# Expert block narrowed from 256 to 192 slots, with the hidden activation's high and low parts packed for the second expert product

A Trainium2 kernel in raw Bass, reviewed for correctness before it was run.

## The reference

~~~python
import numpy as np
import jax
import jax.numpy as jnp
def _softmax(x, axis=-1):
    return jax.nn.softmax(x, axis=axis)
def _gelu(x):
    return jax.nn.gelu(x, approximate=True)
def _silu(x):
    return jax.nn.silu(x)
def _sigmoid(x):
    return jax.nn.sigmoid(x)
def _layernorm(x, axis=-1, eps=1e-05):
    m = jnp.mean(x, axis=axis, keepdims=True)
    v = jnp.var(x, axis=axis, keepdims=True)
    return (x - m) / jnp.sqrt(v + eps)
def _scatter_add(tgt, idx, src, axis=0):
    return tgt.at[idx].add(src)
def _segment_sum(src, seg, n):
    return jax.ops.segment_sum(src, seg, n)
kernel_name = 'mk_perceiver_d1_seqx_r2_ca53b5'
def setup_inputs(seed: int=0):
    np.random.seed(seed)
    _w = jnp.asarray
    def _rec_inputs():
        import jax
        import jax.numpy as jnp
        _rk = jax.random.key(seed)
        x = 7.22e-05 + 1 * jax.random.normal(jax.random.fold_in(_rk, 1), (8, 64, 512), jnp.float32)
        _lenS = 64 - jax.random.randint(jax.random.fold_in(_rk, 7), (8,), 0, max(1, 64 // 4) + 1, jnp.int32)
        _lenS2 = 1601 - jax.random.randint(jax.random.fold_in(_rk, 8), (8,), 0, max(1, 1601 // 4) + 1, jnp.int32)
        _ctx_1024P = jax.random.normal(jax.random.fold_in(_rk, 11), (8, 16, 512), jnp.float32)
        _ctx_1024c = jax.random.dirichlet(jax.random.fold_in(_rk, 511), 0.3 * jnp.ones((16,), jnp.float32), (8, 1601))
        _ctx_1024t = jnp.einsum('bsk,bkd->bsd', _ctx_1024c, _ctx_1024P)
        _ctx_1024t = _ctx_1024t * jax.lax.rsqrt(jnp.mean(jnp.square(_ctx_1024t)) + 1e-12) * 0.953939
        ctx_1024 = 4.13588e-05 + 0.999923 * (_ctx_1024t + 0.3 * jax.random.normal(jax.random.fold_in(_rk, 611), (8, 1601, 512), jnp.float32))
        _validS = jnp.arange(64)[None, :] < _lenS[:, None]
        _validS2 = jnp.arange(1601)[None, :] < _lenS2[:, None]
        _causal = jnp.tril(jnp.ones((64, 64), dtype=bool))
        mask_BxS2_ik0 = jnp.where(jnp.broadcast_to(_validS2[:, :], (8, 1601)), 0, 1).astype(jnp.int32)
        return (x, ctx_1024, mask_BxS2_ik0)
    x, ctx_1024, mask_BxS2_ik0 = _rec_inputs()
    def _L0_xattn_setup():
        import jax, jax.numpy as jnp
        import numpy as np
        B, LQ, LK, D = (4, 1024, 1024, 512)
        H = 16
        HD = D // H
        def _split_heads(x):
            b, l, _ = x.shape
            return x.reshape(b, l, H, HD).transpose(0, 2, 1, 3)
        key = jax.random.key(seed)
        ks = jax.random.split(key, 10)
        s = 0.02
        return {'hidden_states': jax.random.normal(ks[0], (B, LQ, D), jnp.float32), 'context': jax.random.normal(ks[1], (B, LK, D), jnp.float32), 'attention_mask': jax.random.randint(ks[2], (B, LK), 0, 2, jnp.int32), 'q_w': jax.random.normal(ks[3], (D, D), jnp.float32) * s, 'q_b': jnp.zeros((D,), jnp.float32), 'k_w': jax.random.normal(ks[4], (D, D), jnp.float32) * s, 'k_b': jnp.zeros((D,), jnp.float32), 'v_w': jax.random.normal(ks[5], (D, D), jnp.float32) * s, 'v_b': jnp.zeros((D,), jnp.float32)}
    _L0_xattn_all = _L0_xattn_setup()
    _L0_xattn_in = {k: v for k, v in _L0_xattn_all.items() if k in ('q_w', 'q_b', 'k_w', 'k_b', 'v_w', 'v_b')}
    del _L0_xattn_all
    def _L0_attn_setup():
        import jax, jax.numpy as jnp
        import numpy as np
        import math
        HIDDEN = 512
        NUM_LAYERS = 24
        INIT_RANGE = 0.02
        key = jax.random.key(seed)
        k1, k2 = jax.random.split(key)
        B, S, H = (4, 2048, HIDDEN)
        hidden_states = jax.random.normal(k1, (B, S, H), dtype=jnp.float32)
        std = INIT_RANGE / math.sqrt(2.0 * NUM_LAYERS * H)
        W_q = jax.random.normal(k2, (H, H), dtype=jnp.float32) * std
        return {'hidden_states': hidden_states, 'W_q': W_q}
    _L0_attn_all = _L0_attn_setup()
    _L0_attn_in = {k: v for k, v in _L0_attn_all.items() if k in ('W_q',)}
    del _L0_attn_all
    def _L0_ffn_setup():
        import jax, jax.numpy as jnp
        import numpy as np
        D_MODEL = 512
        D_FF = 2048
        NUM_EXPERTS = 8
        TOP_K = 2
        B, S = (4, 512)
        key = jax.random.key(seed)
        ks = jax.random.split(key, 8)
        scale_in = 1.0 / np.sqrt(D_MODEL)
        scale_ff = 1.0 / np.sqrt(D_FF)
        return {'x': jax.random.normal(ks[0], (B, S, D_MODEL), dtype=jnp.float32), 'gate_w': jax.random.normal(ks[1], (D_MODEL, NUM_EXPERTS), dtype=jnp.float32) * scale_in, 'gate_b': jnp.zeros((NUM_EXPERTS,), dtype=jnp.float32), 'w1': jax.random.normal(ks[2], (NUM_EXPERTS, D_MODEL, D_FF), dtype=jnp.float32) * scale_in, 'b1': jnp.zeros((NUM_EXPERTS, D_FF), dtype=jnp.float32), 'w2': jax.random.normal(ks[3], (NUM_EXPERTS, D_FF, D_MODEL), dtype=jnp.float32) * scale_ff, 'b2': jnp.zeros((NUM_EXPERTS, D_MODEL), dtype=jnp.float32)}
    _L0_ffn_all = _L0_ffn_setup()
    _L0_ffn_in = {k: v for k, v in _L0_ffn_all.items() if k in ('gate_w', 'gate_b', 'w1', 'b1', 'w2', 'b2')}
    del _L0_ffn_all
    return {'x': x, 'ctx_1024': ctx_1024, 'mask_BxS2_ik0': mask_BxS2_ik0, 'L0_xattn_q_w': _L0_xattn_in['q_w'], 'L0_xattn_q_b': _L0_xattn_in['q_b'], 'L0_xattn_k_w': _L0_xattn_in['k_w'], 'L0_xattn_k_b': _L0_xattn_in['k_b'], 'L0_xattn_v_w': _L0_xattn_in['v_w'], 'L0_xattn_v_b': _L0_xattn_in['v_b'], 'L0_attn_W_q': _L0_attn_in['W_q'], 'L0_ffn_gate_w': _L0_ffn_in['gate_w'], 'L0_ffn_gate_b': _L0_ffn_in['gate_b'], 'L0_ffn_w1': _L0_ffn_in['w1'], 'L0_ffn_b1': _L0_ffn_in['b1'], 'L0_ffn_w2': _L0_ffn_in['w2'], 'L0_ffn_b2': _L0_ffn_in['b2']}
def reference(x, ctx_1024, mask_BxS2_ik0, L0_xattn_q_w, L0_xattn_q_b, L0_xattn_k_w, L0_xattn_k_b, L0_xattn_v_w, L0_xattn_v_b, L0_attn_W_q, L0_ffn_gate_w, L0_ffn_gate_b, L0_ffn_w1, L0_ffn_b1, L0_ffn_w2, L0_ffn_b2):
    import jax
    import jax.numpy as jnp
    def _L0_xattn_ref(hidden_states, context, attention_mask, q_w, q_b, k_w, k_b, v_w, v_b):
        import jax, jax.numpy as jnp
        import numpy as np
        B, LQ, LK, D = (4, 1024, 1024, 512)
        H = 16
        HD = D // H
        def _split_heads(x):
            b, l, _ = x.shape
            return x.reshape(b, l, H, HD).transpose(0, 2, 1, 3)
        q = _split_heads(hidden_states @ q_w.T + q_b)
        k = _split_heads(context @ k_w.T + k_b)
        v = _split_heads(context @ v_w.T + v_b)
        scores = jnp.einsum('bhqd,bhkd->bhqk', q, k) / jnp.sqrt(jnp.float32(HD))
        mask = (attention_mask > 0)[:, None, None, :]
        scores = jnp.where(mask, -jnp.inf, scores)
        probs = jax.nn.softmax(scores, axis=-1)
        ctx = jnp.einsum('bhqk,bhkd->bhqd', probs, v)
        ctx = ctx.transpose(0, 2, 1, 3).reshape(ctx.shape[0], ctx.shape[2], H * HD)
        return ctx
    def _L0_attn_ref(hidden_states, W_q):
        import jax, jax.numpy as jnp
        import numpy as np
        import math
        HIDDEN = 512
        NUM_LAYERS = 24
        INIT_RANGE = 0.02
        q = jnp.einsum('bsh,oh->bso', hidden_states, W_q)
        pre_attn = jnp.einsum('bso,bto->bst', q, hidden_states)
        attention = jnp.einsum('bst,bth->bsh', pre_attn, hidden_states)
        return attention
    def _L0_ffn_ref(x, gate_w, gate_b, w1, b1, w2, b2):
        import jax, jax.numpy as jnp
        import numpy as np
        D_MODEL = 512
        D_FF = 2048
        NUM_EXPERTS = 8
        TOP_K = 2
        B, S = (4, 512)
        b, s, d = x.shape
        xf = x.reshape(-1, d)
        T = xf.shape[0]
        logits = xf @ gate_w + gate_b
        top_v, top_i = jax.lax.top_k(logits, TOP_K)
        top_w = jax.nn.softmax(top_v, axis=-1)
        cw = jnp.zeros((T, NUM_EXPERTS), dtype=x.dtype)
        cw = cw.at[jnp.arange(T)[:, None], top_i].add(top_w)
        out = jnp.zeros_like(xf)
        for e in range(NUM_EXPERTS):
            h = jax.nn.relu(xf @ w1[e] + b1[e])
            y = h @ w2[e] + b2[e]
            out = out + cw[:, e:e + 1] * y
        return out.reshape(b, s, d)
    x = x + _L0_xattn_ref(_layernorm(x, axis=-1), ctx_1024, mask_BxS2_ik0, L0_xattn_q_w, L0_xattn_q_b, L0_xattn_k_w, L0_xattn_k_b, L0_xattn_v_w, L0_xattn_v_b)
    x = x + _L0_attn_ref(_layernorm(x, axis=-1), L0_attn_W_q)
    x = x + _L0_ffn_ref(_layernorm(x, axis=-1), L0_ffn_gate_w, L0_ffn_gate_b, L0_ffn_w1, L0_ffn_b1, L0_ffn_w2, L0_ffn_b2)
    return x
_drawn_inputs = setup_inputs
def setup_inputs(seed=0):
    import zlib
    import numpy as np
    out = dict(_drawn_inputs(seed))
    spreads = {'L0_xattn_q_b': (0.0, 0.289),
     'L0_xattn_k_b': (0.0, 0.8),
     'L0_xattn_v_b': (0.0, 0.1),
     'L0_ffn_gate_b': (0.0, 0.1),
     'L0_ffn_b1': (0.0, 0.1),
     'L0_ffn_b2': (0.0, 0.1)}
    factors = {}
    for name, (base, spread) in spreads.items():
        noise = np.random.default_rng([zlib.crc32(name.encode()), seed]).standard_normal(out[name].shape)
        drawn = base * np.exp(spread * noise) if base else spread * noise
        out[name] = jnp.asarray(drawn.astype(out[name].dtype))
    for name, factor in factors.items():
        out[name] = (out[name] * factor).astype(out[name].dtype)
    return out
~~~

## The kernel before

This version passed the check below.

Parts that the change does not touch are left out, as marked.

~~~python
from contextlib import ExitStack
import concourse.bass as bass
from concourse import mybir
ALU = mybir.AluOpType
ACT = mybir.ActivationFunctionType
AX = mybir.AxisListType
F32 = mybir.dt.float32
F32R = mybir.dt.float32r
BF16 = mybir.dt.bfloat16
I32 = mybir.dt.int32
U32 = mybir.dt.uint32
P = 128
BANK = 512
B, S, D = 8, 64, 512
T = B * S
TT = T // P
C = D // P
LK = 1601
HD = 32
HPC = P // HD
KT = -(-LK // P)
KP = KT * P
KC = 402
NKC = 4
LKP = KC * NKC
CC = KP // NKC
E, F = 8, 2048
NP = F // 512
FC = 4
HB = FC // 2
SLOTS = 256
ST = SLOTS // P
BLOCKS = T // SLOTS
SCALE = float(HD) ** -0.5
EPS = 1e-5
LOWEST = -3.0e38
def steps_of(last):
    steps = []
    for h in range(2):
        v = [("v", h, j) for j in range((KT + 1) // 2)]
        k = [] if h and last else [("k", 1 - h, j) for j in range(2 * NKC)]
        s = [[("s", 4 * h + r, j) for j in range(NKC)] for r in range(4)]
        e = [("e", 4 * h + r, 0) for r in range(4)]
        d = [("d", 2 * h, 0)]
        r = [("r", 2 * h, 0), ("r", 2 * h + 1, 0)]
# ... lines 46 to 55 left out
STEPS = [steps_of(False), steps_of(True)]
ITEMS = [[s for s in steps if s[0] in "vskr"] for steps in STEPS]
KV = [[s for s in items if s[0] in "kv"] for items in ITEMS]
NW = len(ITEMS[0])
NKV = len(KV[0])
FIRST_K = 2 * NKC
NPT = 2 * (KT + 1)
PTD = 3
TPH = KT // 2 + 1
FILLED = (["att0", "att1", "att2", "att3", "b1", "turn0_0", "turn0_1", "q0_0", "q0_1", "turn0_2", "turn0_3",
           "pre0", "pre1", "own0", "own1", "q1_0", "q1_1", "turn1_0", "turn1_1", "pre2", "pre3", "own2", "own3",
           "turn1_2", "turn1_3", "logits", "earlier", "total", "places", "weights", "b2_0", "b2_1", "b2_2", "b2_3"])
COPIED = [n for n in FILLED if n[:4] == "turn" or n[0] == "q" or n == "b1"]
# ... lines 69 to 85 left out
RING = [[s for s in items if not spare(s)] for items in ITEMS]
# ... lines 87 to 97 left out
def layer(nc, x, ctxT, mask, qwT, kwT, vwT, wqT, bias3, gate_w, gate_b, w1, b1, w2, b2, out):
    with ExitStack() as top:
        def sem(name):
            return top.enter_context(nc.semaphore(name))
        def sb(stack, name, shape, dt):
            return stack.enter_context(nc.sbuf_tensor(name, shape, dt))
        work = [top.enter_context(nc.psum_tensor(f"work{i}", [P, BANK], F32)) for i in range(4)]
        ptp = [top.enter_context(nc.psum_tensor(f"ptp{i}", [P, BANK], F32)) for i in range(3)]
        pv = top.enter_context(nc.psum_tensor("pv", [P, BANK], F32))
# ... lines 107 to 134 left out
        with ExitStack() as m:
# ... lines 136 to 153 left out
            iota_s = sb(m, "iota_s", [P, SLOTS], F32)
            slot_id = sb(m, "slot_id", [P, BLOCKS, ST], F32)
            ones16 = sb(m, "ones16", [P, P], BF16)
            before = sb(m, "before", [P, P], BF16)
            wts = sb(m, "wts", [P, 4, TT], F32)
            best = sb(m, "best", [P, 2, TT, E], F32)
            chosen = sb(m, "chosen", [P, TT, E], BF16)
            place = sb(m, "place", [P, TT, BLOCKS * E], F32)
            total = sb(m, "total", [P, 4], F32)
            crowded = sb(m, "crowded", [P, 1], I32)
            cw = sb(m, "cw", [P, TT, E], F32)
            cw2 = sb(m, "cw2", [P, TT, E], F32)
            cwT = sb(m, "cwT", [E, T], F32)
            placeT = sb(m, "placeT", [E, T], F32)
            place_e = sb(m, "place_e", [E, T], F32R)
            ones_e = sb(m, "ones_e", [E, P], F32R)
            xn = [sb(m, f"xn_{n}", [P, TT, D], F32R) for n in ("hi", "lo")]
            w1s = [sb(m, f"w1_{n}", [P, 2, C, 512], F32R) for n in ("hi", "lo")]
            hf = sb(m, "hf", [P, FC, SLOTS], F32)
            w2s = [sb(m, f"w2_{n}", [P, 2, FC, D], F32R) for n in ("hi", "lo")]
            with ExitStack() as m2:
                gT = sb(m2, "gT", [P, C, T], F32)
                pre = sb(m2, "pre", [P, TT, P], F32)
            hs = [sb(m, f"h_{n}", [P, 2, FC, SLOTS], F32R) for n in ("hi", "lo")]
            xg = [sb(m, f"xg_{n}", [P, C, SLOTS], F32R) for n in ("hi", "lo")]
            pick = sb(m, "pick", [P, TT, SLOTS], F32R)
            put = sb(m, "put", [P, ST, T], F32R)
        vwraw = pr[:, 1:3, 0:D * C // 2].rearrange("p a (b n) -> p a b n", n=D)
        ld_x, ld_b = sem("x_loaded"), sem("biases_loaded")
        ld_qw, ld_vw = sem("q_weight_loaded"), sem("v_weight_loaded")
        ld_kw = [sem(f"k_weight_half_loaded{h}") for h in range(2)]
        ld_raw = [sem(f"context_chunk_loaded{i}") for i in range(2)]
        ld_mask = sem("mask_loaded")
        consts = sem("constants_ready")
        chain = sem("vector_step")
        ln1 = sem("x_normalised")
# ... lines 190 to 218 left out
        placeT_done, flag_done = sem("places_transposed"), sem("crowded_ready")
        pick_done, xg_full, xg_hi, xg_lo = sem("pick_ready"), sem("gathered"), sem("gathered_hi"), sem("gathered_lo")
        row_done, row_full, put_done = sem("expert_places_ready"), sem("places_broadcast"), sem("put_ready")
        y_hi, y_lo, y_put = sem("output_hi"), sem("output_lo"), sem("output_scattered")
# ... lines 223 to 226 left out
        w1_hi, w1_lo, w2_hi, w2_lo = sem("w1_hi"), sem("w1_lo"), sem("w2_hi"), sem("w2_lo")
        h_full, h_relu, h_hi, h_lo = sem("hidden_full"), sem("hidden_relu"), sem("hidden_hi"), sem("hidden_lo")
        p2_used = sem("w2_piece_used")
        y_out = sem("expert_output_added")
        stored = sem("output_stored")
        LASTB, LASTE = B - 1, E - 1
        yb = ptp + [pv]
        block = top.enter_context(nc.Block())
        def own(eng, sem, value):
            eng.wait_ge(sem, value)
            if not isinstance(value, int):
                eng.nop(nofuse=True)
        def overflow(eng, experts):
            eng.wait_ge(flag_done, 1)
            with eng.If(eng.value_load(crowded[0:1, 0:1], min_val=0, max_val=1) > 0):
                experts(1)
                eng.nop(nofuse=True)
        @block.sync
        def _(sp):
            def load_chunk(b, k, first=False):
                if not first:
                    own(sp, c_lo, NKC * b + k - 1)
                src = ctxT[b:b + 1] if isinstance(b, int) else ctxT[bass.ds(b, 1)]
                sp.dma_start(raw[:, k % 2], src[:, :, k * CC:(k + 1) * CC].rearrange(
                    "o (c p) n -> p (o c) n", p=P)).then_inc(ld_raw[k % 2], 16)
            def load_mask(b):
                src = mask[b:b + 1, :] if isinstance(b, int) else mask[bass.ds(b, 1), :]
                sp.dma_start(pr[:, 0, 0:LK].bitcast(I32), src.broadcast_to([P, LK])).then_inc(ld_mask, 16)
            sp.dma_start(brow[:], bias3).then_inc(ld_b, 16)
            def load_kw(h):
                cols = slice(h * D // 2, (h + 1) * D // 2)
                sp.dma_start(kwraw[:, :, cols], kwT[:, cols].rearrange("(c p) n -> p c n", p=P)).then_inc(ld_kw[h], 16)
            load_kw(0)
# ... lines 260 to 296 left out
            def expert(ph, e, fresh=False, last=False):
                for p in range(NP):
# ... lines 299 to 302 left out
                    load_w2(ph, e, p, fresh and p < 2)
            def experts(ph):
                load_w1(ph, 0, 0, ph == 0)
                expert(ph, 0, ph == 0)
# ... lines 307 to 315 left out
        def _(pool):
            pool.memset(ident[:], 0.0).then_inc(consts, 1)
            pool.memset(ones[:], 1.0).then_inc(consts, 1)
            pool.wait_ge(consts, 2)
            pool.affine_select(out=ident[:], in_=ident[:], compare_op=ALU.not_equal, fill=1.0, base=0,
                               pattern=[[-1, P]], channel_multiplier=1).then_inc(consts, 1)
            for q in qbd:
                pool.memset(q[:].bitcast(F32), 0.0).then_inc(consts, 1)
            pool.memset(pr[:, :, LKP:KP], 0.0).then_inc(consts, 1)
            pool.wait_ge(consts, 6)
            def ctx_lo(b, k):
                own(pool, c_hi, NKC * b + k + 1)
                sl = slice(k * CC, (k + 1) * CC)
                pool.tensor_tensor(cx[1][:, :, sl], raw[:, k % 2], cx[0][:, :, sl].bitcast(F32),
                                   ALU.subtract).then_inc(c_lo, 1)
            pool.wait_ge(c_lo, 1)
            for k in range(1, NKC):
                ctx_lo(0, k)
            with pool.Fori(1, B) as b:
                for k in range(NKC):
                    ctx_lo(b, k)
            pool.wait_ge(c_lo, NKC * B)
            pool.sem_inc(att_over, 1)
            pool.wait_ge(att_over, 4)
            pool.memset(pre[:], 0.0).then_inc(zeroed, 1)
            pool.iota(iota_e[:], pattern=[[0, TT], [1, E]], base=0, channel_multiplier=0,
                      allow_small_or_imprecise_dtypes=True).then_inc(zeroed, 1)
            pool.iota(iota_s[:], pattern=[[1, SLOTS]], base=1, channel_multiplier=0,
                      allow_small_or_imprecise_dtypes=True).then_inc(zeroed, 1)
            pool.iota(slot_id[:], pattern=[[SLOTS, BLOCKS], [P, ST]], base=1, channel_multiplier=1,
                      allow_small_or_imprecise_dtypes=True).then_inc(zeroed, 1)
            pool.memset(ones16[:], 1.0).then_inc(zeroed, 1)
            pool.wait_ge(zeroed, 5)
            pool.affine_select(out=before[:], in_=ones16[:], compare_op=ALU.is_gt, fill=0.0, base=0,
                               pattern=[[1, P]], channel_multiplier=-1).then_inc(zeroed, 1)
            for t in range(TT):
                pool.wait_ge(x_hi, t + 1)
                pool.tensor_tensor(xn[1][:, t], hn[:, t], xn[0][:, t].bitcast(F32), ALU.subtract).then_inc(x_lo, 1)
            def expert(ph, e, fresh=False):
                n = e + E * ph
                for p in range(NP):
                    if not (fresh and p < 2):
                        own(pool, p2_used, NP * n + p - 1)
                    for f in range(FC):
                        own(pool, h_relu, FC * (NP * n + p) + f + 1)
                        pool.tensor_copy(hs[0][:, p % 2, f], hf[:, f]).then_inc(h_hi, 1)
            def experts(ph):
                expert(ph, 0, ph == 0)
                with pool.Fori(1, E) as e:
                    expert(ph, e)
            experts(0)
            overflow(pool, experts)
        @block.scalar
        def _(act):
            def copy(dst, src, signal):
                act.activation(dst, src, ACT.Copy).then_inc(signal, 1)
            def ctx_hi(b, k):
                act.wait_ge(ld_raw[k % 2], 16 * (2 * b + k // 2 + 1))
                copy(cx[0][:, :, k * CC:(k + 1) * CC], raw[:, k % 2], c_hi)
            def root(o, ts):
                act.wait_ge(var_done, o)
                act.activation(stat[:, 44 + ts[0]:45 + ts[-1]], stat[:, 40 + ts[0]:41 + ts[-1]],
                               ACT.Sqrt).then_inc(root_done, 1)
            def key_hi(h, j, bank):
                k, m = j // 2, j % 2
                act.activation(kk[0][:, m, k * KC:(k + 1) * KC], work[bank][:, 0:KC], ACT.Identity,
                               bias=biasT[:, C + 2 * h + m:C + 2 * h + m + 1]).then_inc(kv_hi, 1)
            def kv_item(b, last, step):
# ... lines 384 to 419 left out
            for c in range(C):
                act.wait_ge(t_full, C + 2 + c)
                act.activation(qT[:, c], yb[c][:], ACT.Identity, bias=biasT[:, c:c + 1]).then_inc(q_done, 1)
            def exponentials(b, r):
                act.wait_ge(nmx_done, 8 * b + r + 1)
# ... lines 425 to 432 left out
            LAST_READ = {(CC * (k + 1) - 1) // (2 * P): k for k in range(NKC)}
# ... lines 434 to 457 left out
            def w1_part(ph, e, p, fresh=False):
                s, n = p % 2, e + E * ph
                act.wait_ge(ld_w1[s], 16 * (2 * n + p // 2 + 1))
                if not fresh:
                    act.wait_ge(h_full, HB * (NP * n + p - 1))
                copy(w1s[0][:, s], w1raw[:, s], w1_hi)
            def w2_part(ph, e, p, fresh=False):
                s, n = p % 2, e + E * ph
                act.wait_ge(ld_w2[s], 16 * (2 * n + p // 2 + 1))
                if not fresh:
                    act.wait_ge(p2_used, NP * n + p - 1)
                copy(w2s[0][:, s], w2raw[:, s], w2_hi)
            def first_weights(p):
# ... lines 471 to 484 left out
            act.wait_ge(m_full, filled("b1"))
            copy(b1T[:], pv[:, 0:P], m_out)
            root(2, half(0))
            turned(0, 0)
# ... lines 489 to 495 left out
            inputs_hi(half(0))
            q_copied(1)
            turned(1, 0)
            turned(1, 1)
            root(5, half(1))
            turned(1, 2)
            turned(1, 3)
            inputs_hi(half(1))
            first_weights(1)
            def gathered(n):
                for i in range(2):
                    act.wait_ge(xg_full, 2 * n + i + 1)
                    copy(xg[0][:, 2 * i:2 * i + 2], work[2 + i][:].rearrange("p (c n) -> p c n", c=2), xg_hi)
            def outputs(n):
                act.wait_ge(p2_used, NP * (n + 1))
                if not (isinstance(n, int) and n == 0):
                    act.wait_ge(y_put, TT * n)
                for i in range(ST):
                    copy(ys[0][:, i], yb[i][:], y_hi)
            def expert(ph, e, fresh=False, first=False, last=False):
                n = e + E * ph
                for p in range(NP):
                    if p == NP - 1 and not last:
                        w1_part(ph, e + 1, 0)
                    if p < NP - 1 and not (fresh and p == 0):
                        w1_part(ph, e, p + 1)
                    if not (fresh and p < 2):
                        w2_part(ph, e, p)
                    for f in range(FC):
                        c = FC * (NP * n + p) + f
                        if f % 2 == 0:
                            act.wait_ge(h_full, HB * (NP * n + p) + f // 2 + 1)
                        if not (fresh and p == 0):
                            act.wait_ge(h_lo, c - 3)
                        col = 16 * e + FC * p + f
                        bias = b1T[:, col:col + 1] if isinstance(e, int) else b1T[:, bass.ds(col, 1)]
                        act.activation(hf[:, f], work[f // 2][:, (f % 2) * SLOTS:(f % 2 + 1) * SLOTS],
# ... lines 533 to 535 left out
                if not last:
                    gathered(n + 1)
            def experts(ph):
                if ph:
                    w1_part(ph, 0, 0)
# ... lines 541 to 551 left out
        def _(pe):
            PASSES = ((0, 0), (0, 1), (1, 0))
# ... lines 554 to 686 left out
            def self_products(u):
# ... lines 688 to 691 left out
                for t in half(u):
                    pe.wait_ge(pre_done, 2 * (t + 1))
                    pe.matmul(work[t][:], pre[:, t], hn[:, t], start=True, stop=True).then_inc(m_full, 1)
            def logits(ts):
                for t in ts:
                    pe.wait_ge(m_out, copied(f"turn1_{t}"))
                    last = plain(work[0][:, t * E:(t + 1) * E], lambda c: hT[:, c, t * P:(t + 1) * P],
                                 lambda c: gw[:, c])
                return last
            turn_tiles(0, half(0))
            q_products(0)
            pe.wait_ge(m_out, copied("b1"))
            turn_tiles(0, half(1))
            self_products(0)
            q_products(1)
            turn_tiles(1, half(0))
            self_products(1)
            pe.wait_ge(ld2[2], 16)
            logits(half(0))
            turn_tiles(1, half(1))
            logits(half(1)).then_inc(m_full, 1)
            pe.wait_ge(zeroed, 6)
            pe.wait_ge(chosen_done, 1)
            for t in range(TT):
                for u in range(t + 1):
                    last = pe.matmul(work[1][:, t * E:(t + 1) * E], (before if u == t else ones16)[:], chosen[:, u],
                                     start=(u == 0), stop=(u == t))
            last.then_inc(m_full, 1)
            for t in range(TT):
                last = pe.matmul(yb[0][:, 0:E], ones16[:], chosen[:, t],
                                 start=(t == 0), stop=(t == TT - 1))
            last.then_inc(m_full, 1)
            def gather(n):
                pe.wait_ge(pick_done, TT * (n + 1))
                for c in range(C):
                    dst = work[2 + c // 2][:, (c % 2) * SLOTS:(c % 2 + 1) * SLOTS]
                    for t in range(TT):
                        for i in range(2):
# ... lines 730 to 733 left out
            def places(n):
                pe.wait_ge(row_done, n + 1)
                pe.wait_ge(y_out, TT * (n + 1))
                pe.matmul(yb[2][:], ones_e[:], place_e[:], start=True, stop=True).then_inc(row_full, 1)
            def scatter(n):
                pe.wait_ge(put_done, ST * (n + 1))
                pe.wait_ge(y_lo, ST * (n + 1))
                for t in range(TT):
                    if t >= 2:
# ... lines 743 to 748 left out
            def hidden(n, p, fresh=False):
                s = p % 2
                pe.wait_ge(w1_lo, NP * n + p + 1)
                if p == 0:
                    pe.wait_ge(xg_lo, 2 * (n + 1))
                for f in range(FC):
                    if f % 2 == 0 and not fresh:
                        pe.wait_ge(h_relu, FC * (NP * n + p) + f - 2)
                    last = products(work[f // 2][:, (f % 2) * SLOTS:(f % 2 + 1) * SLOTS],
                             lambda i, c: w1s[i][:, s, c, f * P:(f + 1) * P],
                             lambda i, c: xg[i][:, c])
                    if f % 2:
                        last.then_inc(h_full, 1)
            def second(n, p):
                s = p % 2
                pe.wait_ge(w2_lo, NP * n + p + 1)
                if p == 0:
                    if isinstance(n, int) and n == 0:
                        pe.wait_ge(y_out, TT)
                    else:
                        pe.wait_ge(y_lo, ST * n)
                for f in range(FC):
                    pe.wait_ge(h_lo, FC * (NP * n + p) + f + 1)
                    for st in range(ST):
                        for i, k in PASSES:
                            last = pe.matmul(yb[st][:], hs[i][:, s, f, st * P:(st + 1) * P], w2s[k][:, s, f],
                                             start=(p == 0 and f == 0 and (i, k) == (0, 0)),
                                             stop=(p == NP - 1 and f == FC - 1 and (i, k) == (1, 0)))
                last.then_inc(p2_used, 1)
            def biases():
                pe.wait_ge(cwT_done, 1)
                pe.wait_ge(ld2[5], 16)
                for t in range(TT):
                    pe.matmul(yb[t][:], cwT[:, t * P:(t + 1) * P], b2s[:], start=True, stop=True).then_inc(m_full, 1)
            def turn_rows():
                for t in range(TT):
                    last = pe.transpose(yb[2][0:E, t * P:(t + 1) * P], place[:, t, 0:E], ident[:])
                last.then_inc(m_full, 1)
                pe.wait_ge(cw_done, 1)
                for t in range(TT):
                    last = pe.transpose(yb[3][0:E, t * P:(t + 1) * P], cw[:, t], ident[:])
                last.then_inc(m_full, 1)
            def expert(n, first=False, last=False):
                for p in range(NP):
                    if p == 2 and not last:
                        gather(n + 1)
                    if p == 2:
                        places(n)
                    if p < NP - 1:
                        hidden(n, p + 1)
                    elif not last:
# ... lines 800 to 803 left out
                    if p == 0 and not first:
                        scatter(n - 1)
            def experts(ph):
                gather(E * ph)
                hidden(E * ph, 0, ph == 0)
# ... lines 809 to 819 left out
        def _(dve):
# ... lines 821 to 826 left out
            def layer_norm(src, dst, signal, o, ts=range(TT)):
# ... lines 828 to 835 left out
                v, root, y, z = (stat[:, c + ts[0]:c + 1 + ts[-1]] for c in (40, 44, 32, 48))
                dve.tensor_scalar(v, mv[:, ts[0]:ts[-1] + 1, 1], EPS, None, ALU.add).then_inc(var_done, 1)
                dve.wait_ge(root_done, o)
                for ins in (lambda: dve.reciprocal(y, root),
# ... lines 840 to 845 left out
                for t in ts:
                    dve.tensor_scalar(dst[:, t], src[:, t], mv[:, t, 0:1], stat[:, 32 + t:33 + t],
                                      ALU.subtract, ALU.mult).then_inc(signal, 1)
            def convert_mask(b):
                dve.wait_ge(ld_mask, 16 * (b + 1))
                dve.tensor_scalar(negmask[:, 0:LK], pr[:, 0, 0:LK].bitcast(I32), 0.0, LOWEST,
                                  ALU.is_gt, ALU.mult).then_inc(mask_done, 1)
            def weight_lo(i, w, whole):
                dve.wait_ge(w_hi, i)
                dve.tensor_tensor(w[1], whole, w[0].bitcast(F32), ALU.subtract).then_inc(w_lo, 1)
            def kw_lo(h):
                cols = slice(h * D // 2, (h + 1) * D // 2)
# ... lines 858 to 861 left out
            dve.tensor_tensor(cx[1][:, :, 0:CC], raw[:, 0], cx[0][:, :, 0:CC].bitcast(F32),
                              ALU.subtract).then_inc(c_lo, 1)
            dve.wait_ge(ld_x, 16)
            layer_norm(xin, xin, ln1, 1)
            def key_lo(h, j, bank):
# ... lines 867 to 869 left out
                dve.scalar_tensor_tensor(out=kk[1][:, m, sl], in0=work[bank][:, 0:KC],
                                         scalar=biasT[:, col:col + 1], in1=kk[0][:, m, sl].bitcast(F32),
                                         op0=ALU.add, op1=ALU.subtract).then_inc(w_free, 1)
            def query_blocks(b, h):
                def parts(a):
# ... lines 875 to 878 left out
                for a in range(HPC):
                    src, (hi, lo) = parts(a)
                    dve.tensor_copy(hi, src).then_inc(qbd_done, 1)
                own(dve, qbd_done, (2 * b + h) * 2 * HPC + HPC)
                for a in range(HPC):
                    src, (hi, lo) = parts(a)
                    dve.tensor_tensor(lo, src, hi.bitcast(F32), ALU.subtract).then_inc(qbd_done, 1)
            def item(b, last, step):
                kind, a, k = step
# ... lines 888 to 892 left out
                elif kind == "v":
                    n = min(2, KT - 2 * k)
                    dve.tensor_tensor(vv[1][:, 2 * k:2 * k + n, :],
                                      bank[:, 0:n * 2 * P].rearrange("p (n d) -> p n d", n=n),
                                      vv[0][:, 2 * k:2 * k + n, :].bitcast(F32), ALU.subtract).then_inc(w_free, 1)
                elif kind == "s":
                    own(dve, w_full, count(b, last, step))
                    sl = slice(k * KC, (k + 1) * KC)
                    dve.tensor_tensor_reduce(pr[:, a % 4, sl], bank[:, 0:KC], negmask[:, sl], SCALE, LOWEST,
                                             ALU.add, ALU.max, smx[:, a, k:k + 1]).then_inc(w_free, 1)
                    if k == NKC - 1:
                        dve.wait_ge(w_free, count(b, last, step))
# ... lines 905 to 912 left out
            def reciprocal(b, r):
                dve.wait_ge(exp_done, 8 * b + r + 1)
                dve.reciprocal(rinv[:, r:r + 1], rsum[:, r:r + 1]).then_inc(rinv_done, 1)
                dve.wait_ge(rinv_done, 8 * b + r + 1)
                dve.tensor_scalar(diag[:, r % 4], ident[:], rinv[:, r:r + 1], None, ALU.mult).then_inc(diag_done, 1)
            def pt_item(b, j):
                dve.wait_ge(pt_hi, NPT * b + j + 1)
                n = min(2, KT - 2 * (j % TPH))
                dve.tensor_tensor(pt[1][:, j % PTD, 0:n],
                                  ptp[j % PTD][:, 0:n * 2 * P].rearrange("p (n d) -> p n d", n=n),
                                  pt[0][:, j % PTD, 0:n].bitcast(F32), ALU.subtract).then_inc(pt_lo, 1)
            def group_out(b, last, g):
                dve.wait_ge(pt_used, NPT * b + TPH * (g + 1) + PTD)
# ... lines 926 to 969 left out
            def w1_part(n, p):
                s = p % 2
                dve.wait_ge(w1_hi, NP * n + p + 1)
                dve.tensor_tensor(w1s[1][:, s], w1raw[:, s], w1s[0][:, s].bitcast(F32),
                                  ALU.subtract).then_inc(w1_lo, 1)
            def w2_part(n, p):
                s = p % 2
                dve.wait_ge(w2_hi, NP * n + p + 1)
                dve.tensor_tensor(w2s[1][:, s], w2raw[:, s], w2s[0][:, s].bitcast(F32),
                                  ALU.subtract).then_inc(w2_lo, 1)
            def add(name, ts):
                for t in ts:
                    dve.wait_ge(m_full, filled(f"{name}{t}"))
                    step(dve.tensor_tensor(xs[:, t], xs[:, t], work[t][:], ALU.add))
                join()
            def blocks(ts):
                for t in ts:
                    dve.wait_ge(m_full, filled(f"pre{t}"))
                    for a in range(2):
                        r = slice(S * a, S * (a + 1))
                        dve.tensor_copy(pre[r, t, r], yb[t][r, r]).then_inc(pre_done, 1)
            for u in range(2):
                add("att", half(u))
                layer_norm(xs, hn, ln2, 2 + u, half(u))
            w1_part(0, 0)
            w2_part(0, 0)
            dve.wait_ge(zeroed, 6)
            for u in range(2):
                blocks(half(u))
                add("own", half(u))
                layer_norm(xs, hn, ln2, 4 + u, half(u))
            dve.wait_ge(ld2[3], 16)
            dve.wait_ge(m_full, filled("logits"))
            dve.tensor_copy(ones_e[:], ones[0:E, :]).then_inc(placeT_done, 1)
            step(dve.tensor_tensor(logit[:], work[0][:, 0:TT * E].rearrange("p (t e) -> p t e", t=TT), gb[:], ALU.add))
            join()
            for t in range(TT):
                step(dve.max(top8[:, t], logit[:, t]))
            join()
            for t in range(TT):
                step(dve.max_index(idx8[:, t], top8[:, t], logit[:, t]))
            dve.tensor_tensor(wts[:, 0], top8[:, :, 1], top8[:, :, 0], ALU.subtract).then_inc(gate_diff, 1)
            join()
            step(dve.tensor_copy(idxf[:], idx8[:]))
# ... lines 1014 to 1017 left out
            join()
            dve.tensor_tensor(chosen[:], best[:, 0], best[:, 1], ALU.add).then_inc(chosen_done, 1)
            dve.wait_ge(m_full, filled("earlier"))
            dve.wait_ge(chosen_done, 1)
            dve.scalar_tensor_tensor(out=place[:, :, 0:E], in0=work[1][:, 0:TT * E].rearrange("p (t e) -> p t e", t=TT),
                                     scalar=1.0, in1=chosen[:], op0=ALU.add, op1=ALU.mult).then_inc(place_done, 1)
            dve.wait_ge(place_done, 1)
            def picks(n):
                for t in range(TT):
                    col = place[:, t, n:n + 1] if isinstance(n, int) else place[:, t, bass.ds(n, 1)]
                    dve.tensor_scalar(pick[:, t], iota_s[:], col, None, ALU.is_equal).then_inc(pick_done, 1)
            def gathered(n):
                for i in range(2):
                    dve.wait_ge(xg_hi, 2 * n + i + 1)
                    dve.tensor_tensor(xg[1][:, 2 * i:2 * i + 2], work[2 + i][:].rearrange("p (c n) -> p c n", c=2),
                                      xg[0][:, 2 * i:2 * i + 2].bitcast(F32), ALU.subtract).then_inc(xg_lo, 1)
            def row(n, e):
                mine = ident[0:E, e:e + 1] if isinstance(e, int) else ident[0:E, bass.ds(e, 1)]
                dve.tensor_scalar(place_e[:], placeT[:], mine, None, ALU.mult).then_inc(row_done, 1)
            def puts(ph, n):
                dve.wait_ge(row_full, n + 1)
                for st in range(ST):
                    dve.tensor_scalar(put[:, st], yb[2][:], slot_id[:, ph, st:st + 1], None,
                                      ALU.is_equal).then_inc(put_done, 1)
            def outputs(n):
                for i in range(ST):
                    dve.wait_ge(y_hi, ST * n + i + 1)
                    dve.tensor_tensor(ys[1][:, i], yb[i][:], ys[0][:, i].bitcast(F32), ALU.subtract).then_inc(y_lo, 1)
            def add_outputs(n, e):
                dve.wait_ge(y_out, TT * (n + 1))
                for t in range(TT):
                    dve.wait_ge(y_put, TT * n + t + 1)
                    col = cw[:, t, e:e + 1] if isinstance(e, int) else cw[:, t, bass.ds(e, 1)]
                    dve.scalar_tensor_tensor(out=xs[:, t], in0=yb[2 + t % 2][:], scalar=col, in1=xs[:, t],
                                             op0=ALU.mult, op1=ALU.add).then_inc(y_out, 1)
            def biases():
                for t in range(TT):
                    dve.wait_ge(m_full, filled(f"b2_{t}"))
                    dve.tensor_tensor(xs[:, t], xs[:, t], yb[t][:], ALU.add).then_inc(y_out, 1)
            def expert(ph, e, fresh=False, first=False, last=False):
                n = e + E * ph
                for p in range(NP):
                    if p == NP - 1 and not last:
                        w1_part(n + 1, 0)
                    if p < NP - 1 and not (fresh and p == 0):
                        w1_part(n, p + 1)
                    if not (fresh and p < 2):
                        w2_part(n, p)
                    for f in range(FC):
                        c = FC * (NP * n + p) + f
                        dve.wait_ge(h_hi, c + 1)
                        dve.tensor_tensor(hs[1][:, p % 2, f], hf[:, f], hs[0][:, p % 2, f].bitcast(F32),
                                          ALU.subtract).then_inc(h_lo, 1)
                    if p == 0 and not first:
                        outputs(n - 1)
                    if p == 0 and isinstance(n, int) and n == 0:
                        biases()
                    if p == 1:
                        if not first:
                            add_outputs(n - 1, e - 1)
                        row(n, e)
                        if not last:
                            picks(n + 1)
                    if p == 2:
                        puts(ph, n)
                if not last:
                    gathered(n + 1)
            def experts(ph):
                if ph:
                    w1_part(E * ph, 0)
                    picks(E * ph)
                    gathered(E * ph)
                expert(ph, 0, ph == 0, first=True)
                with dve.Fori(1, LASTE) as e:
                    expert(ph, e)
                expert(ph, LASTE, last=True)
                outputs(E * ph + LASTE)
                add_outputs(E * ph + LASTE, LASTE)
                dve.wait_ge(y_out, TT * (E * (ph + 1) + 1))
            picks(0)
            w1_part(0, 1)
            w2_part(0, 1)
            dve.wait_ge(gate_exp, 1)
            step(dve.tensor_scalar(wts[:, 0], wts[:, 1], 1.0, None, ALU.add))
            step(dve.tensor_scalar(place[:, :, E:2 * E], place[:, :, 0:E], -float(SLOTS), None, ALU.add))
            join()
            step(dve.reciprocal(wts[:, 2], wts[:, 0]))
            join()
            step(dve.tensor_tensor(wts[:, 3], wts[:, 1], wts[:, 2], ALU.mult))
            gathered(0)
            dve.wait_ge(m_full, filled("total"))
            step(dve.tensor_reduce(total[:, 0:1], yb[0][:, 0:E], AX.X, ALU.max))
            join()
            for k, dst in ((0, cw), (1, cw2)):
                step(dve.tensor_tensor(dst[:], best[:, k], wts[:, 2 + k].rearrange("p (t o) -> p t o", o=1)
                                       .broadcast_to([P, TT, E]), ALU.mult))
            join()
            dve.tensor_tensor(cw[:], cw[:], cw2[:], ALU.add).then_inc(cw_done, 1)
            dve.tensor_scalar(crowded[:], total[:, 0:1], float(SLOTS), None, ALU.is_gt).then_inc(flag_done, 1)
            dve.wait_ge(m_full, filled("places"))
            step(dve.tensor_copy(placeT[:], yb[2][0:E, :]))
            dve.wait_ge(m_full, filled("weights"))
            dve.tensor_copy(cwT[:], yb[3][0:E, :]).then_inc(cwT_done, 1)
            join()
            experts(0)
            overflow(dve, experts)
            dve.sem_inc(result_done, 1)
def kernel(**inputs):
# ... lines 1126 to 1132 left out
    arrays = {
# ... lines 1134 to 1137 left out
        "gate_w": a("L0_ffn_gate_w"), "gate_b": np.tile(a("L0_ffn_gate_b"), TT).reshape(1, TT * E),
# ... lines 1139 to 1142 left out
    args = [nc.dram_tensor(n, v.shape, mybir.dt.from_np(v.dtype), kind="ExternalInput").ap()
            for n, v in arrays.items()]
    out = nc.dram_tensor("out", (T, D), F32, kind="ExternalOutput").ap()
# ... lines 1146 to 1149 left out
~~~

## The change

Each expert gets 192 token slots per phase instead of 256, so the gather, first product, relu and split work on fewer columns. The last 64 slots put their high and low parts side by side in one 128-column stationary operand, so the second product needs five matmuls per 128 hidden units instead of six. Partitions 64 to 127 of the second output tile then hold the low-part contribution of the same slots as partitions 0 to 63, and the scatter matrix adds the two because their slot ids are equal. Overflow is covered by up to two further phases over all experts.

~~~diff
--- before.py
+++ after.py
@@ -27,11 +27,13 @@
 E, F = 8, 2048
 NP = F // 512
 FC = 4
 HB = FC // 2
-SLOTS = 256
-ST = SLOTS // P
-BLOCKS = T // SLOTS
+SLOTS = 192
+ST = 2
+TAIL = SLOTS - P
+BLOCKS = -(-T // SLOTS)
+LANES = (slice(0, P), slice(P, 2 * P), slice(2 * P, 2 * P + TAIL), slice(2 * P + TAIL, 3 * P))
 SCALE = float(HD) ** -0.5
 EPS = 1e-5
 LOWEST = -3.0e38
 def steps_of(last):
@@ -173,9 +175,9 @@
             w2s = [sb(m, f"w2_{n}", [P, 2, FC, D], F32R) for n in ("hi", "lo")]
             with ExitStack() as m2:
                 gT = sb(m2, "gT", [P, C, T], F32)
                 pre = sb(m2, "pre", [P, TT, P], F32)
-            hs = [sb(m, f"h_{n}", [P, 2, FC, SLOTS], F32R) for n in ("hi", "lo")]
+            hs = sb(m, "h", [P, 2, FC, 3 * P], F32R)
             xg = [sb(m, f"xg_{n}", [P, C, SLOTS], F32R) for n in ("hi", "lo")]
             pick = sb(m, "pick", [P, TT, SLOTS], F32R)
             put = sb(m, "put", [P, ST, T], F32R)
         vwraw = pr[:, 1:3, 0:D * C // 2].rearrange("p a (b n) -> p a b n", n=D)
@@ -238,9 +240,10 @@
                 eng.nop(nofuse=True)
         def overflow(eng, experts):
             eng.wait_ge(flag_done, 1)
             with eng.If(eng.value_load(crowded[0:1, 0:1], min_val=0, max_val=1) > 0):
-                experts(1)
+                for ph in range(1, BLOCKS):
+                    experts(ph)
                 eng.nop(nofuse=True)
         @block.sync
         def _(sp):
             def load_chunk(b, k, first=False):
@@ -343,10 +346,14 @@
             pool.iota(iota_s[:], pattern=[[1, SLOTS]], base=1, channel_multiplier=0,
                       allow_small_or_imprecise_dtypes=True).then_inc(zeroed, 1)
             pool.iota(slot_id[:], pattern=[[SLOTS, BLOCKS], [P, ST]], base=1, channel_multiplier=1,
                       allow_small_or_imprecise_dtypes=True).then_inc(zeroed, 1)
+            pool.wait_ge(zeroed, 4)
+            pool.tensor_scalar(slot_id[TAIL:P, :, 1], slot_id[TAIL:P, :, 1], -float(TAIL), None,
+                               ALU.add).then_inc(zeroed, 1)
+            pool.wait_ge(zeroed, 5)
             pool.memset(ones16[:], 1.0).then_inc(zeroed, 1)
-            pool.wait_ge(zeroed, 5)
+            pool.wait_ge(zeroed, 6)
             pool.affine_select(out=before[:], in_=ones16[:], compare_op=ALU.is_gt, fill=0.0, base=0,
                                pattern=[[1, P]], channel_multiplier=-1).then_inc(zeroed, 1)
             for t in range(TT):
                 pool.wait_ge(x_hi, t + 1)
@@ -357,9 +364,10 @@
                     if not (fresh and p < 2):
                         own(pool, p2_used, NP * n + p - 1)
                     for f in range(FC):
                         own(pool, h_relu, FC * (NP * n + p) + f + 1)
-                        pool.tensor_copy(hs[0][:, p % 2, f], hf[:, f]).then_inc(h_hi, 1)
+                        pool.tensor_copy(hs[:, p % 2, f, LANES[0]], hf[:, f, 0:P])
+                        pool.tensor_copy(hs[:, p % 2, f, LANES[2]], hf[:, f, P:SLOTS]).then_inc(h_hi, 1)
             def experts(ph):
                 expert(ph, 0, ph == 0)
                 with pool.Fori(1, E) as e:
                     expert(ph, e)
@@ -504,9 +512,9 @@
             first_weights(1)
             def gathered(n):
                 for i in range(2):
                     act.wait_ge(xg_full, 2 * n + i + 1)
-                    copy(xg[0][:, 2 * i:2 * i + 2], work[2 + i][:].rearrange("p (c n) -> p c n", c=2), xg_hi)
+                    copy(xg[0][:, 2 * i:2 * i + 2], work[2 + i][:, 0:2 * SLOTS].rearrange("p (c n) -> p c n", c=2), xg_hi)
             def outputs(n):
                 act.wait_ge(p2_used, NP * (n + 1))
                 if not (isinstance(n, int) and n == 0):
                     act.wait_ge(y_put, TT * n)
@@ -709,9 +717,9 @@
             pe.wait_ge(ld2[2], 16)
             logits(half(0))
             turn_tiles(1, half(1))
             logits(half(1)).then_inc(m_full, 1)
-            pe.wait_ge(zeroed, 6)
+            pe.wait_ge(zeroed, 7)
             pe.wait_ge(chosen_done, 1)
             for t in range(TT):
                 for u in range(t + 1):
                     last = pe.matmul(work[1][:, t * E:(t + 1) * E], (before if u == t else ones16)[:], chosen[:, u],
@@ -768,13 +776,12 @@
                     else:
                         pe.wait_ge(y_lo, ST * n)
                 for f in range(FC):
                     pe.wait_ge(h_lo, FC * (NP * n + p) + f + 1)
-                    for st in range(ST):
-                        for i, k in PASSES:
-                            last = pe.matmul(yb[st][:], hs[i][:, s, f, st * P:(st + 1) * P], w2s[k][:, s, f],
-                                             start=(p == 0 and f == 0 and (i, k) == (0, 0)),
-                                             stop=(p == NP - 1 and f == FC - 1 and (i, k) == (1, 0)))
+                    for st, i, k in ((0, 0, 0), (0, 0, 1), (0, 1, 0), (1, 2, 0), (1, 2, 1)):
+                        last = pe.matmul(yb[st][:], hs[:, s, f, i * P:(i + 1) * P], w2s[k][:, s, f],
+                                         start=(p == 0 and f == 0 and (i, k) in ((0, 0), (2, 0))),
+                                         stop=(p == NP - 1 and f == FC - 1 and (i, k) in ((1, 0), (2, 1))))
                 last.then_inc(p2_used, 1)
             def biases():
                 pe.wait_ge(cwT_done, 1)
                 pe.wait_ge(ld2[5], 16)
@@ -992,9 +999,9 @@
                 add("att", half(u))
                 layer_norm(xs, hn, ln2, 2 + u, half(u))
             w1_part(0, 0)
             w2_part(0, 0)
-            dve.wait_ge(zeroed, 6)
+            dve.wait_ge(zeroed, 7)
             for u in range(2):
                 blocks(half(u))
                 add("own", half(u))
                 layer_norm(xs, hn, ln2, 4 + u, half(u))
@@ -1028,9 +1035,9 @@
                     dve.tensor_scalar(pick[:, t], iota_s[:], col, None, ALU.is_equal).then_inc(pick_done, 1)
             def gathered(n):
                 for i in range(2):
                     dve.wait_ge(xg_hi, 2 * n + i + 1)
-                    dve.tensor_tensor(xg[1][:, 2 * i:2 * i + 2], work[2 + i][:].rearrange("p (c n) -> p c n", c=2),
+                    dve.tensor_tensor(xg[1][:, 2 * i:2 * i + 2], work[2 + i][:, 0:2 * SLOTS].rearrange("p (c n) -> p c n", c=2),
                                       xg[0][:, 2 * i:2 * i + 2].bitcast(F32), ALU.subtract).then_inc(xg_lo, 1)
             def row(n, e):
                 mine = ident[0:E, e:e + 1] if isinstance(e, int) else ident[0:E, bass.ds(e, 1)]
                 dve.tensor_scalar(place_e[:], placeT[:], mine, None, ALU.mult).then_inc(row_done, 1)
@@ -1065,10 +1072,12 @@
                         w2_part(n, p)
                     for f in range(FC):
                         c = FC * (NP * n + p) + f
                         dve.wait_ge(h_hi, c + 1)
-                        dve.tensor_tensor(hs[1][:, p % 2, f], hf[:, f], hs[0][:, p % 2, f].bitcast(F32),
-                                          ALU.subtract).then_inc(h_lo, 1)
+                        dve.tensor_tensor(hs[:, p % 2, f, LANES[1]], hf[:, f, 0:P], hs[:, p % 2, f, LANES[0]].bitcast(F32),
+                                          ALU.subtract)
+                        dve.tensor_tensor(hs[:, p % 2, f, LANES[3]], hf[:, f, P:SLOTS],
+                                          hs[:, p % 2, f, LANES[2]].bitcast(F32), ALU.subtract).then_inc(h_lo, 1)
                     if p == 0 and not first:
                         outputs(n - 1)
                     if p == 0 and isinstance(n, int) and n == 0:
                         biases()
@@ -1098,9 +1107,11 @@
             w1_part(0, 1)
             w2_part(0, 1)
             dve.wait_ge(gate_exp, 1)
             step(dve.tensor_scalar(wts[:, 0], wts[:, 1], 1.0, None, ALU.add))
-            step(dve.tensor_scalar(place[:, :, E:2 * E], place[:, :, 0:E], -float(SLOTS), None, ALU.add))
+            for ph in range(1, BLOCKS):
+                step(dve.tensor_scalar(place[:, :, ph * E:(ph + 1) * E], place[:, :, 0:E], -float(ph * SLOTS), None,
+                                       ALU.add))
             join()
             step(dve.reciprocal(wts[:, 2], wts[:, 0]))
             join()
             step(dve.tensor_tensor(wts[:, 3], wts[:, 1], wts[:, 2], ALU.mult))
~~~

## The check

The check is the build for the chip, then a run in the instruction-level simulator with its race detector on. The run must end, and the outputs must be finite and agree with the reference within bounds. The ways it can end:

A. it passes
B. a data race: two accesses to the same memory (SBUF, PSUM or DRAM) that nothing orders, a PSUM bank conflict among them
C. a semaphore race: a wait that different increments can meet, or an increment or clear that is not ordered with a wait and can change what the wait sees
D. deadlock or hang: instructions wait on each other for ever, whether the build finds the cycle, the simulator stops, or the run times out
E. NaN or inf turns up in an output or on the way
F. wrong values: finite, but they differ from the reference by more than the check allows
G. a read of memory that was never written or still holds another tile's data, or an access out of bounds
H. the build refuses the kernel: no space, an operand or instruction that the hardware rules do not allow, or a check of the builder such as low-precision accumulation
I. the chip stops the program with an error

## The review, before the run

**Packing.** `LANES` is 0:128, 128:256, 256:320 and 320:384. Pool writes lanes 0 and 2, and DVE writes lanes 1 and 3, so all 384 columns of `hs` are written before PE reads them. PE reads `i * P:(i + 1) * P`, so i=0 is high, i=1 is low, and i=2 is the packed tail.

Bank `yb[0]` gets (0,0), (0,1), (1,0), starting at (0,0) and stopping at (1,0). Bank `yb[1]` gets (2,0), (2,1), with matching start and stop. Each bank has one start, at p=0 and f=0. All 128 rows of `yb[1]` are written, so `outputs` reads nothing stale.

**Slot ids.** The iota gives 1 + p + 192·ph + 128·st. For st=1, rows 0..63 hold 129..192. Rows 64..127 hold 193..256, and subtracting `TAIL` = 64 makes them 129..192 as well. `put` therefore has two ones for a tail token, and the scatter sums high and low. The packed form also adds low times low, which is harmless.

**Least trusted place: the split pairs without their own increment.** The first `pool.tensor_copy(hs[:, p % 2, f, LANES[0]], hf[:, f, 0:P])` has no `then_inc`; only the second raises `h_hi`. DVE has the same shape with `h_lo`. Counts are unchanged at one per (p, f), so `h_hi, c + 1`, `h_lo, c - 3` and PE's `h_lo` wait still match.

Coverage of the first instruction relies on completion in order within one engine. The Trainium skill's PSUM page calls these queues strict FIFO and says engine-attached updates fire on completion. PE already relies on this with `last.then_inc`. On DVE, the `ones_e` copy raises only `placeT_done`, for which no wait is shown, and PE reads `ones_e` after `row_done`. The first DVE op reads lane 0 only after `h_hi`, the two ops of a pair write disjoint lanes, and neither reads or overwrites what the other writes or reads, so no same-engine wait is missing within a pair.

**Reuse.** Pool overwrites `hs[:, p % 2]` after `p2_used`. ACT overwrites `hf[:, f]` after `h_lo`, which follows both DVE reads and, through `h_hi`, both Pool reads.

**Aliasing.** `hs` shrinks from 16 to 12 KiB per partition and still lies over `gT` (8 KiB) and `pre` (2 KiB). First writes follow `h_relu`, hence `h_full`, hence every PE read of those two. `xg` starts at 12 KiB, past `pre`, so the early `pick` and `xg` writes stay clear. Tensors after `iota_s` move by small amounts; they appear to be used only after the `att_over` handshake, though part of that is not shown.

**`zeroed`.** Pool raises pre 1, iota_e 2, iota_s 3, slot_id 4, the correction 5, ones16 6, `before` 7. The waits at 4, 5 and 6 are all reachable, and PE and DVE now wait for 7. The in-place `tensor_scalar` starts at partition 64 and waits for the iota.

**Shapes.** Two 192-column groups occupy 384 of a bank's 512 words. ACT and DVE `gathered` slice `0:2 * SLOTS` before the rearrange, giving [P, 2, 192]. The bank sharing order is unchanged.

**Phases.** `BLOCKS` is 3, so `place` has 24 columns and n reaches 23. Columns for phases 1 and 2 subtract 192 and 384, matching `slot_id`. Unchosen tokens hold 0 and then negative values, so they never match. `crowded` compares against 192. Shown counts use n = e + 8·ph, so a third phase continues them. With 1024 assignments over eight experts the mean load is 128, so overflow is unlikely. If it is taken, unmatched slots give a zero `put`.

**Build.** Space shrinks overall; `hs` stays F32R with F32R writers. The moving size of 192 is even and within one bank.

Remaining doubts are how the detector treats the unsignalled half of each pair, and lines not shown that might depend on the old sizes.

Chances: A 80%, B 8%, C 1%, D 2%, E 1%, F 3%, G 1%, H 3%, I 1%.

Forecast: A

## The result

The version passed the check. It also gave the right result on a Trainium2 chip.

## An earlier try

An earlier version of this change failed with a data race:

~~~text
RaceCondition: Serialization hazard (Pool instruction with Q7 core 4 writing SBUF partitions 64-79 then Pool instruction with Q7 core 0 writing SBUF partitions 64-79): the earlier instruction is Pool instruction #46 and engine Pool is only synchronized with Pool instructions through #42 when the current instruction issues; two Q7 cores both reading, or both writing, the same 16 SBUF partitions at the same time can corrupt data and hang the Pool engine (seen on trn2 hardware). Make the Pool engine wait for the earlier instruction's completion before it issues the current one.
Earlier instruction:
I-532 :  PL Iota out=[dt.float32@slot_id_set:[[6, 128], [2, 3]]] pattern=[[192, 3]] base=1 channel_multiplier=1 
Current instruction:
I-534 :  PL Iota out=[dt.float32@slot_id_set+385:[[6, 64], [2, 3]]] pattern=[[192, 3]] base=129 channel_multiplier=1  update:S[late_constants_ready]++1
~~~

From that version to this one:

~~~diff
--- before.py
+++ after.py
@@ -339,23 +339,24 @@
                     ctx_lo(b, k)
             pool.wait_ge(c_lo, NKC * B)
             pool.sem_inc(att_over, 1)
             pool.wait_ge(att_over, 4)
             pool.memset(pre[:], 0.0).then_inc(zeroed, 1)
             pool.iota(iota_e[:], pattern=[[0, TT], [1, E]], base=0, channel_multiplier=0,
                       allow_small_or_imprecise_dtypes=True).then_inc(zeroed, 1)
             pool.iota(iota_s[:], pattern=[[1, SLOTS]], base=1, channel_multiplier=0,
                       allow_small_or_imprecise_dtypes=True).then_inc(zeroed, 1)
-            pool.iota(slot_id[:, :, 0], pattern=[[SLOTS, BLOCKS]], base=1, channel_multiplier=1,
-                      allow_small_or_imprecise_dtypes=True)
-            for lanes in (slice(0, TAIL), slice(TAIL, P)):
-                pool.iota(slot_id[lanes, :, 1], pattern=[[SLOTS, BLOCKS]], base=1 + P, channel_multiplier=1,
-                          allow_small_or_imprecise_dtypes=True).then_inc(zeroed, 1)
+            pool.iota(slot_id[:], pattern=[[SLOTS, BLOCKS], [P, ST]], base=1, channel_multiplier=1,
+                      allow_small_or_imprecise_dtypes=True).then_inc(zeroed, 1)
+            pool.wait_ge(zeroed, 4)
+            pool.tensor_scalar(slot_id[TAIL:P, :, 1], slot_id[TAIL:P, :, 1], -float(TAIL), None,
+                               ALU.add).then_inc(zeroed, 1)
+            pool.wait_ge(zeroed, 5)
             pool.memset(ones16[:], 1.0).then_inc(zeroed, 1)
             pool.wait_ge(zeroed, 6)
             pool.affine_select(out=before[:], in_=ones16[:], compare_op=ALU.is_gt, fill=0.0, base=0,
                                pattern=[[1, P]], channel_multiplier=-1).then_inc(zeroed, 1)
             for t in range(TT):
                 pool.wait_ge(x_hi, t + 1)
                 pool.tensor_tensor(xn[1][:, t], hn[:, t], xn[0][:, t].bitcast(F32), ALU.subtract).then_inc(x_lo, 1)
             def expert(ph, e, fresh=False):
                 n = e + E * ph
~~~

## Which parts matter

Each of these was run through the same check:

- the change without its part at lines 242 to 348 (from `experts(1)`) of the kernel before: deadlocked ("DeadlockException: Deadlock detected! / simulate(): machine quiescent with 37 timeline(s) still parked — deadlock: /   core 0 I-1364: parked on SemWait { wait: SyncWait { sync_type: semaphore, id: 112, ant_name: Some("variance_ready"), wait_mode: sem_ge_imm, wait_value: Some(4), wait_reg: None }, receive_overhead_ns: 8 }")
- the change without its part at lines 361 to 508 (from `pool.tensor_copy(hs[0][:, p % 2, f], hf[:, f]).then_inc(h_hi, 1)`) of the kernel before: was refused by the build ("AssertionError: tensor_copy partition size mismatch: AP[0] has 2 partitions, AP[1] has 128 partitions /   line 318, in layer: @block.gpsimd /   line 373, in _: experts(0)")
- the change without its part at lines 713 to 776 (from `pe.wait_ge(zeroed, 6)`) of the kernel before: was refused by the build ("IndexError: too many indices for AP: access pattern is 3-dimensional, but 4 were indexed /   line 825, in _: experts(0) /   line 819, in experts: expert(E * ph, first=True)")

## Why

**The correction at partition 64.** This is the riskiest place, and the earlier try shows the hazard there. In that try a full-height iota wrote `slot_id[:, :, 0]`. A later iota wrote column 1 of the upper 64 partitions, with no Pool wait between them.

The two wrote different bytes. The tool shows the outputs at `slot_id_set` and at `slot_id_set+385`, both with step 2. The race was still reported, because core 4 wrote partitions 64-79 in the first and core 0 wrote them in the second. An instruction that starts at partition 64 therefore splits its work over the cores differently.

The Trainium skill's GPSIMD Engine Reference explains how two Pool instructions can overlap. A core begins its share of the next instruction while other cores may still be writing the previous one.

The passing version still has a Pool instruction that starts at partition 64, `pool.tensor_scalar(slot_id[TAIL:P, :, 1], ...)`. It is fenced on both sides:

- `pool.wait_ge(zeroed, 4)` covers `pre`, `iota_e`, `iota_s` and the iota whose values it corrects.
- `pool.wait_ge(zeroed, 5)` stands before `pool.memset(ones16[:], 1.0)`. No byte is shared there. The wait keeps core 4's write to partitions 64-79 behind core 0's. Dropping this second wait alone was not run, but the reported rule covers it.

**The count of `zeroed`.** Pool raises it seven times: `pre` 1, `iota_e` 2, `iota_s` 3, `slot_id` 4, the correction 5, `ones16` 6, `before` 7. PE and DVE wait for 7.

The run without the part from `experts(1)` shows the link. Pool then reaches only 6. In DVE order come the layer norms numbered 2 and 3, then `dve.wait_ge(zeroed, 7)`, then the layer norm numbered 4, which would raise the variance signal to 4. DVE stops at the middle step. The message shows an instruction parked on `variance_ready` at 4, so that waiter depends on DVE, and DVE depends on a seventh increment that never comes.

The opposite slip is PE and DVE both left at 6, where nothing shown would keep PE's read of `before` behind Pool's write. With PE alone left at 6, `pe.wait_ge(chosen_done, 1)` still puts that read behind DVE's wait for 7. Neither was run on its own.

**Packing.** Pool writes lanes 0 and 2, DVE writes lanes 1 and 3, and together they fill 0..383 of `hs`. PE reads three blocks of 128. Each of `yb[0]` and `yb[1]` has one start, at p=0, f=0, and `yb[1]` gets all 128 rows.

The two builds with one part left out were refused because `hs` is now a single tensor. They show that its writers and readers must change together; they say nothing about values.

**Pairs with one signal.** In each pair only the second instruction raises `h_hi` or `h_lo`. Both Pool halves span the same 128 partitions, so the core split does not change between them. Neither half reads the other's output. The detector accepted both pairs.

**Tail ids.** Rows 0..63 and rows 64..127 of `slot_id[:, 0, 1]` both hold 129..192. `put` thus has two ones for a tail token, and the scatter adds the high and low parts. Without the subtraction of `TAIL`, the upper rows would hold 193..256, the low part of a tail token would be lost, and later tokens could match wrongly. Not run.

**Not settled.** Nothing shown says whether `crowded` was 1 in the checked run. The arithmetic of phases 1 and 2 is consistent on reading (offsets 192 and 384 on both sides), but no run shown proves their values.

## On a chip

The version gave the right result on a Trainium2 chip, but nothing shown says how often it was run or whether the overflow phases were taken. The version that ran has both fences, so a correct chip run does not show that they are needed; the tool message, which says the hazard was seen on trn2 hardware, carries that point.

## The review in hindsight

The forecast was right. The steps that decided it were the lane coverage, the seven `zeroed` increments against the new waits, and the tail ids that repeat 129..192.

There is one real flaw. The review wrote "The in-place `tensor_scalar` starts at partition 64 and waits for the iota." It treated that wait as a data dependence, and checked the wait at 5 only for being reachable. It never asked why `ones16`, a different buffer, needed a wait in front of it.

That was the fault of the earlier try and the place that deserved the least trust. The review put the least trust in the two pairs with one signal instead; these were sound. Nothing in its reasoning would have flagged a version without the wait at 5.

## What to carry to other kernels

When a GPSIMD instruction starts at a partition other than its neighbours' start, check for a completion wait before it and after it, even if the instructions touch different bytes; the hazard reported above is about the same 16 partitions under two cores. When a constant is added to a counted setup chain, recount every increment and raise every wait that stands for the end of the chain: in the run above, waits for 7 against six increments deadlocked, and the parked wait that was reported was on another semaphore. When two tensors are merged into one, change all writers and readers together.
